# A change to a kernel

A Trainium2 kernel in raw Bass. Each change is traced through the code before it is run; then its result is given, and at the end why.

## The inputs

From the reference program:

~~~python
kernel_name = 'mk_adj_seq_d2_adj_r2_1f9991'
~~~

The reference program's inputs, by name, type and shape:

~~~text
x: float32 [16, 512, 256]
adj: int32 [16, 512, 512]
L0_gnn_Wq: float32 [2, 128, 256]
L0_gnn_bq: float32 [2, 128]
L0_gnn_Wk: float32 [2, 128, 256]
L0_gnn_bk: float32 [2, 128]
L0_gnn_Wc: float32 [2, 256, 256]
L0_gnn_ln_g: float32 [2, 256]
L0_gnn_ln_b: float32 [2, 256]
L1_gnn_Wq: float32 [256, 256]
L1_gnn_bq: float32 [256]
L1_gnn_Wk: float32 [256, 256]
L1_gnn_bk: float32 [256]
L1_gnn_Wv: float32 [256, 256]
L1_gnn_bv: float32 [256]
L1_gnn_Wo: float32 [256, 256]
L1_gnn_bo: float32 [256]
L1_gnn_gamma: float32 [256]
L1_gnn_beta: float32 [256]
~~~

## The kernel

This version passes the check below. Parts that the changes do not touch are left out, as marked.

~~~python
from contextlib import ExitStack
import concourse.bass as bass
from concourse import mybir
P = 128
NB, N, D = 16, 512, 256
F = 128
H, HD = 8, 32
NT = N // P
DC = D // P
LN_EPS = 1e-5
L0_SCALE = float(F) ** -0.5
L1_SCALE = float(HD) ** -0.5
MASKED = -1e30
ALL_MASKED = 1e28
BIG = 3e38
LOOP_SLOTS = [("H", 2, "i"), ("L", 1, "i+1"), ("H", 3, "i"), ("H", 4, "i"), ("H", 5, "i"), ("L", 0, "i+2"),
              ("H", 6, "i"), ("H", 7, "i"), ("H", 0, "i+1"), ("H", 1, "i+1")]
# ... lines 18 to 58 stand in the diff
    ALU, ACT = mybir.AluOpType, mybir.ActivationFunctionType
    x_v = x.rearrange("b (t p) d -> b p t d", p=P)
    adj_v = adj.rearrange("b (t p) k -> b p t k", p=P)
    out_v = out.rearrange("b (t p) d -> b p t d", p=P)
    ctx = ExitStack()
    with ctx:
        def sb(name, shape, dt=fp32):
            return ctx.enter_context(nc.sbuf_tensor(name, shape, dt))
        def sem(name):
            return ctx.enter_context(nc.semaphore(name))
        wq0 = sb("wq0", [P, 2, 2, DC, F], fp32r)
        wk0 = sb("wk0", [P, 2, 2, DC, F], fp32r)
        wc0 = sb("wc0", [P, 2, 2, DC, D], fp32r)
        wq1 = sb("wq1", [P, 2, DC, D], fp32r)
        wk1 = sb("wk1", [P, 2, DC, D], fp32r)
        wv1 = sb("wv1", [P, 2, DC, D], fp32r)
        wo1 = sb("wo1", [P, DC, D])
        bq0 = sb("bq0", [P, 2])
        bk0 = sb("bk0", [P, 2])
        bq1 = sb("bq1", [P, DC])
        bk1 = sb("bk1", [P, DC])
        gain_c = sb("gain_c", [P, 2, DC])
        shift_c = sb("shift_c", [P, 2, DC])
        bx1 = sb("bx1", [P, D])
        bv1 = sb("bv1", [P, D])
# ... lines 84 to 87 left out
        shift_wide = sb("shift_wide", [P, 2, DC, P])
# ... lines 89 to 92 left out
        adj_t = sb("adj_t", [P, NT, N], i32)
        mask_a0 = sb("mask_a0", [P, NT, N], bf16)
# ... lines 95 to 105 left out
        v1 = sb("v1", [P, NT, D])
        pt_h = sb("pt_h", [P, 4, NT, N])
# ... lines 108 to 127 left out
        raw, at = {}, 0
        for name, width in (("wq0", 2 * DC * F), ("wk0", 2 * DC * F), ("wc0", 2 * DC * D),
                            ("wq1", DC * D), ("wk1", DC * D), ("wv1", DC * D)):
            raw[name] = raw_flat[:, at:at + width]
            at += width
        ps_s = [ctx.enter_context(nc.psum_tensor(f"ps_s{n}", [P, N], fp32)) for n in range(2)]
        ps_t = [ctx.enter_context(nc.psum_tensor(f"ps_t{n}", [P, NT, P], fp32)) for n in range(2)]
        ps_j = [[ctx.enter_context(nc.psum_tensor(f"ps_j{a}{h}", [P, N], fp32)) for h in range(2)]
                for a in range(2)]
        bounce = nc.dram_tensor("bounce", [DC, 4, HD, 4, N], fp16).ap()
        weights_in = sem("weights_in")
        ident_zero, ident_in, half_in = sem("ident_zero"), sem("ident_in"), sem("half_in")
        x_in, adj_in = sem("x_in"), sem("adj_in")
        mask0_ready, mask1_ready = sem("mask0_ready"), sem("mask1_ready")
        maskh_ready = [sem(f"maskh{r}_ready") for r in range(NT)]
        scores_done, masked, exps = sem("scores_done"), sem("masked"), sem("exps")
        transposed, copied_act, copied_dve = sem("transposed"), sem("copied_act"), sem("copied_dve")
        done = {j: sem(f"{j}_done") for j in
                ("X", "QK", "AV", "XW", "X2", "Q", "K", "V", "O", "RB", "WO")}
# ... lines 147 to 153 stand in the diff
        bounced = [sem(f"bounced{c}") for c in range(DC)]
        stacked = [sem(f"stacked{c}") for c in range(DC)]
        rinv_ready, r_l_ready = sem("rinv_ready"), sem("r_l_ready")
        sum_f_ready, r_h_ready, r_wide_ready = sem("sum_f_ready"), sem("r_h_ready"), sem("r_wide_ready")
        rb_ready, ot_ready = sem("rb_ready"), sem("ot_ready")
        y_ready = {s: sem(f"y_ready_{s}") for s in "LF"}
        stats_ready = {s: sem(f"stats_ready_{s}") for s in "LF"}
        aggregated = {s: sem(f"aggregated_{s}") for s in "LF"}
        moments_ready = {s: sem(f"moments_ready_{s}") for s in "LF"}
        rstd_ready = {s: sem(f"rstd_ready_{s}") for s in "LF"}
        normed = {s: sem(f"normed_{s}") for s in "LF"}
        gained = {s: sem(f"gained_{s}") for s in "LF"}
        ln_done = {s: sem(f"ln_done_{s}") for s in "LF"}
# ... lines 167 to 189 stand in the diff
            def before_loop_body(i):
                return [("WO", 0, i - 1, 0), ("XW", 1, i + 1, 1)]
            with loop(0, LOOPS) as i:
                walk(block(slots_before(i), named(LOOP_SLOTS, i), jobs=named(LOOP_JOBS, i),
                           last=before_loop_body(i), before=True, after=("H", 2, i + 1)))
            i = LOOPS
            walk(block(slots_before(i), named(TAIL_SLOTS, i), jobs=named(TAIL_JOBS, i),
                       last=before_loop_body(i), before=True))
        class block:
            def __init__(self, q0, slots, pre=(), jobs=(), last=(), before=False, after=None):
                self.q0, self.slots, self.before, self.after = q0, slots, before, after
                self.n = len(slots) * NT
                in_bank = {pair: (name, b, l) for name, pair, b, l in last if pair is not None}
                self.pre, self.jobs = [], {}
                for name, pair, b, l in pre:
                    halves = range(PARTS.get(name, 2))
                    self.pre += [(name, pair, b, l, half, in_bank.get(pair)) for half in halves]
                    in_bank[pair] = (name, b, l)
                for name, pair, b, l, steps in jobs:
                    for half, k in enumerate(steps):
                        self.jobs.setdefault(k, []).append((name, pair, b, l, half, in_bank.get(pair)))
                    in_bank[pair] = (name, b, l)
            def tile(self, k):
                s, r = k // NT, k % NT
                if s < len(self.slots):
                    return (self.q0 + s, r, *self.slots[s])
                return None if self.after is None else (self.q0 + s, r, *self.after)
            def tiles_at(self, k, ahead):
                first = not self.before and k == 0
                ks = range(0 if first else k + ahead, k + ahead + 1)
                return [t for t in map(self.tile, ks) if t is not None]
            def slot_of(self, kind, n, b):
                for s, (kind_, n_, b_) in enumerate(self.slots):
                    same_graph = b is b_ or (isinstance(b, int) and isinstance(b_, int) and b == b_)
                    if (kind_, n_) == (kind, n) and same_graph:
                        return self.q0 + s
                return self.q0 - 1
            def late_jobs(self, k):
                got = list(self.jobs.get(k - 1, ()))
# ... lines 229 to 253 stand in the diff
                             src.rearrange("(c p) e -> p c e", p=P)).then_inc(weights_in, 16)
            for dst, src in ((bq1[:], l1["bq"]), (bk1[:], l1["bk"]),
                             (gain_c[:].rearrange("p l c -> p (l c)"), l0["g_c"]),
                             (shift_c[:].rearrange("p l c -> p (l c)"), l0["b_c"])):
                sp.dma_start(dst, src).then_inc(weights_in, 16)
            for dst, src in ((bv1, l1["bv"]), (bo1, l1["bo"])):
                sp.dma_start(dst[:], src.partition_broadcast(P)).then_inc(weights_in, 16)
            for n, (g, s) in enumerate(((l0["g"][0], l0["b"][0]), (l0["g"][1], l0["b"][1]), (l1["g"], l1["b"]))):
                sp.dma_start(gain[:, n], g.partition_broadcast(P)).then_inc(weights_in, 16)
                sp.dma_start(shift[:, n], s.partition_broadcast(P)).then_inc(weights_in, 16)
            def load_adj(b):
                sp.wait_ge(mask0_ready, b)
                settle(sp)
                sp.dma_start(adj_t[:], adj_v[b]).then_inc(adj_in, 16)
            def load_x(b):
                sp.wait_ge(y_ready["L"], 2 * (2 * (b - 1) + 1))
                settle(sp)
                sp.dma_start(x0[:], x_v[b]).then_inc(x_in, 16)
            def copy_mask1(b):
                if not early(b, 1):
                    for r in range(NT):
                        sp.wait_ge(maskh_ready[r], 16 * b)
                        settle(sp)
                sp.wait_ge(mask0_ready, b + 1)
                settle(sp)
                sp.dma_start(mask_a1[:], mask_a0[:]).then_inc(mask1_ready, 16)
            def copy_maskh(b, tiles, each):
                for r in range(NT):
                    sp.wait_ge(masked, tiles + each * (r + 1))
                    settle(sp)
                    sp.wait_ge(mask1_ready, 16 * (b + 1))
                    settle(sp)
                    sp.dma_start(mask_h[:, r], mask_a1[:, r]).then_inc(maskh_ready[r], 16)
            def stack_parts(c, b, tiles):
                for j in "QK":
                    sp.wait_ge(hi_ready[j], DC * b + c + 1)
                    settle(sp)
                    sp.wait_ge(lo_ready[j], DC * b + c + 1)
                    settle(sp)
                sp.dma_start(bounce[c].rearrange("g d a n -> (g d) a n"), parts[:, c]).then_inc(bounced[c], 16)
                sp.wait_ge(bounced[c], 16 * (b + 1))
                settle(sp)
                if not early(tiles, 1):
                    sp.wait_ge(scores_done, tiles)
# ... lines 298 to 310 left out
            with sp.Fori(0, LOOPS) as i:
                q0 = slots_before(i)
# ... lines 313 to 315 left out
                copy_maskh(i + 1, (q0 + 7) * NT, 1)
                copy_mask1(i + 2)
                stack_parts(1, i + 1, (q0 + 8) * NT)
            q0 = slots_before(LOOPS)
            stack_parts(0, LOOPS + 1, (q0 + 3) * NT)
            copy_maskh(LOOPS + 1, (q0 + 6) * NT, 1)
            stack_parts(1, LOOPS + 1, (q0 + 7) * NT)
        @blk.gpsimd
        def _(pool):
            pool.memset(ident[:], 1.0).then_inc(ident_zero, 1)
            pool.memset(minus_half[:], -0.5).then_inc(half_in, 1)
            pool.wait_ge(ident_zero, 1)
            pool.affine_select(out=ident[:], in_=ident[:], compare_op=ALU.is_equal, fill=0.0, base=0,
# ... lines 329 to 338 stand in the diff
            def rstd_of(s, c):
                pool.wait_ge(moments_ready[s], c + 1)
                pool.tensor_tensor(rstd[s][:], var_eps[s][:], minus_half[:], ALU.pow).then_inc(rstd_ready[s], 1)
            def gain_and_shift(s, c, y, norm, dst):
                g = gain[:, norm:norm + 1, :].to_broadcast([P, NT, D])
                h = shift[:, norm:norm + 1, :].to_broadcast([P, NT, D])
                pool.tensor_tensor(dst[:], y[:], g, ALU.mult).then_inc(gained[s], 1)
                pool.wait_ge(gained[s], c + 1)
                pool.tensor_tensor(dst[:], dst[:], h, ALU.add).then_inc(ln_done[s], 1)
# ... lines 348 to 351 left out
            def residual(b):
                pool.wait_ge(ln_done["L"], 2 * b + 2)
                pool.tensor_tensor(y_f[:], x2[:], bo1[:].unsqueeze(1).to_broadcast([P, NT, D]), ALU.add)\
                    .then_inc(xres_ready, 1)
            def finish(b):
                rstd_of("F", b)
                pool.wait_ge(rstd_ready["F"], b + 1)
                settle(pool)
                for t in range(NT):
                    last = pool.tensor_scalar(y_f[:, t], y_f[:, t], minus_mean["F"][:, t:t + 1],
                                              rstd["F"][:, t:t + 1], ALU.add, ALU.mult)
                last.then_inc(normed["F"], 1)
                pool.wait_ge(normed["F"], b + 1)
                gain_and_shift("F", b, y_f, 2, y_f)
# ... lines 366 to 374 stand in the diff
            with pool.Fori(0, LOOPS) as i:
                residual(i)
                make_mask(i + 2, (slots_before(i) - 2) * NT)
                layer_norm_l0(i + 1, 1, x2)
                layer_norm_l0(i + 2, 0, x1)
                finish(i)
            residual(NB - 2)
            layer_norm_l0(NB - 1, 1, x2)
            finish(NB - 2)
            residual(NB - 1)
            finish(NB - 1)
        @blk.tensor
# ... lines 387 to 392 stand in the diff
                    pe.wait_ge(qk_ready, 2 * (2 * b + l) + half + 1)
                if name == "XW":
                    pe.wait_ge(xw_ready, 2 * (2 * b + l) + half + 1)
                if name == "AV":
                    pe.wait_ge(y_ready["L"], 2 * (2 * b + l) + half + 1)
                if name == "X2":
                    pe.wait_ge(xt2_ready, 2 * b + half + 1)
                if name == "QH":
                    pe.wait_ge(lo_ready["QK"[half]], DC * b + l + 1)
                if name == "V":
                    pe.wait_ge(v_ready, 2 * b + half + 1)
                if name == "OG":
                    pe.wait_ge(rb_ready if half else ot_ready, FIRST + 2 * b + l + 1)
                if name == "WO":
                    pe.wait_ge(y_ready["F"], FIRST + 2 * b + half + 1)
                return ps_j[pair][half]
            def scores(q, r, kind, n, b):
                n_tile = NT * q + r
                if not early(n_tile, 2):
                    pe.wait_ge(masked, n_tile - 1)
# ... lines 413 to 424 left out
            def split_product(dst, lhs, rhs):
                terms = [(a, c, e) for e in range(DC) for a, c in PART_PAIRS]
                for n, (a, c, e) in enumerate(terms):
                    last = pe.matmul(dst, lhs(a, e), rhs(c, e), start=n == 0, stop=n == len(terms) - 1)
                return last
            def transposes(q, r, kind, n, b):
                pe.wait_ge(exps, NT * q + r + 1)
                if not early(NT * q + r, 2):
                    pe.wait_ge(*(copied(q, r - 2) if r >= 2 else copied(q - 1, r + 2)))
                for t in range(NT):
                    last = pe.transpose(ps_t[r % 2][:, t], probs[:, r, t * P:(t + 1) * P], ident[:])
# ... lines 436 to 441 stand in the diff
                    else:
                        pe.wait_ge(normed["L"], 2 * b + 1)
                    src = y_l if l else x0
                    out_bank = bank(pair, half, before)
                    for t in range(NT):
                        last = pe.transpose(out_bank[:, t * P:(t + 1) * P], src[:, t, half * P:(half + 1) * P], ident[:])
                    last.then_inc(done["X"], 1)
                if name == "X2":
                    pe.wait_ge(normed["L"], 2 * b + 2)
                    out_bank = bank(pair, half, before)
                    for t in range(NT):
                        last = pe.transpose(out_bank[:, t * P:(t + 1) * P], y_l[:, t, half * P:(half + 1) * P], ident[:])
# ... lines 454 to 459 stand in the diff
                    last.then_inc(done["QK"], 1)
                if name == "AV":
                    r = half
                    pe.wait_ge(*copied(blk_.slot_of("L", l, b), r))
                    if r == 0:
                        pe.wait_ge(xw_ready, 2 * L + 2)
                    out_bank = bank(pair, r // 2, before if r % 2 == 0 else None)
                    for t in range(NT):
                        last = pe.matmul(out_bank[:, (r % 2) * D:(r % 2 + 1) * D], pt_l[:, t, r * P:(r + 1) * P],
                                         xw[:, l, t], start=t == 0, stop=t == NT - 1)
                    last.then_inc(done["AV"], 1)
                if name == "XW":
                    pe.wait_ge(xt_ready, 2 * L + 2)
                    out_bank = bank(pair, half, before)
# ... lines 474 to 477 left out
                    last.then_inc(done["XW"], 1)
                if name == "QH":
                    pe.wait_ge(xt2_ready, 2 * b + 2)
                    out_bank = bank(pair, half, before)
                    w = (wq1, wk1)[half]
                    last = split_product(out_bank[:], lambda a, c: w[:, a, c, l * P:(l + 1) * P],
                                         lambda a, c: xt2[:, a, c])
                    last.then_inc(done["QK"[half]], 1)
                if name == "V":
                    pe.wait_ge(xt2_ready, 2 * b + 2)
                    out_bank = bank(pair, half, before)
                    for t in range(2):
                        at = (2 * half + t) * P
                        last = split_product(out_bank[:, t * D:(t + 1) * D],
                                             lambda a, c: xt2[:, a, c, at:at + P], lambda a, c: wv1[:, a, c])
# ... lines 493 to 508 stand in the diff
                        pe.wait_ge(r_wide_ready, 2 * b + g + 1)
                        out_bank = bank(pair, 1, before)
                        for t in range(NT):
                            last = pe.transpose(out_bank[:, t * P:(t + 1) * P],
                                                r_wide[:, t].rearrange("p h d -> p (h d)"), ident[:])
                        last.then_inc(done["RB"], 1)
                if name == "WO":
                    pe.wait_ge(ot_ready, FIRST + 2 * b + 2)
                    out_bank = bank(pair, half, before)
                    for t in range(2):
                        at = (2 * half + t) * P
                        for g in range(2):
                            last = pe.matmul(out_bank[:, t * D:(t + 1) * D], ot[:, g, at:at + P], wo1[:, g],
                                             start=g == 0, stop=g == 1)
                    last.then_inc(done["WO"], 1)
            def walk(b_):
                for j in b_.pre:
                    job(*j, b_)
                for k in range(b_.n):
                    ahead = b_.tiles_at(k, AHEAD)
                    if k == 0 and not b_.before:
                        for t in ahead:
                            scores(*t)
                        ahead = []
                    transposes(*b_.tile(k))
                    for t in ahead:
# ... lines 535 to 561 stand in the diff
            def exp(q, r, kind, n, b):
                tile = NT * q + r
                act.wait_ge(masked, tile + 1)
                if not early(tile, 4):
# ... lines 566 to 569 left out
            def copy_tile(q, r, kind, n, b):
                act.wait_ge(transposed, NT * q + r + 1)
                dst = (pt_l if kind == "L" else pt_h[:, n % 4])[:, :, r * P:(r + 1) * P]
                act.activation(dst, ps_t[r % 2][:], ACT.Copy).then_inc(copied_act, 1)
            def job(name, pair, b, l, half, before, blk_):
                L = 2 * b + l
# ... lines 576 to 581 stand in the diff
                if name == "X2":
                    act.wait_ge(done["X2"], 2 * b + half + 1)
                    act.activation(xt2[:, 0, half], bank, ACT.Copy).then_inc(xt2_hi, 1)
                if name == "QK":
                    act.wait_ge(done["QK"], 2 * L + half + 1)
                    dst, bias = ((qt0, bq0), (kt0, bk0))[half]
                    act.activation(dst[:, 0], bank, ACT.Identity, bias=bias[:, l:l + 1]).then_inc(qk_hi, 1)
                if name == "XW" and l == 0:
                    act.wait_ge(done["XW"], 2 * L + half + 1)
                    act.activation(xw[:, 0, 2 * half:2 * half + 2].rearrange("p t e -> p (t e)"), bank, ACT.Copy)\
                        .then_inc(xw_ready, 1)
                if name == "QH":
                    act.wait_ge(done["QK"[half]], DC * b + l + 1)
                    if not early(b, 1):
                        act.wait_ge(bounced[l], 16 * b)
# ... lines 597 to 603 stand in the diff
                    act.activation(rb[:], ps_j[pair][1][:], ACT.Copy).then_inc(rb_ready, 1)
            def walk(b_):
                for j in b_.pre:
                    job(*j, b_)
                for k in range(b_.n):
                    for t in b_.tiles_at(k, 1):
                        exp(*t)
                    copy_now(b_, k)
                    for j in b_.late_jobs(k):
# ... lines 613 to 625 stand in the diff
            def mask(q, r, kind, n, b):
                tile = NT * q + r
                dve.wait_ge(scores_done, tile + 1)
                if not early(tile, 4):
                    dve.wait_ge(exps, tile - 3)
                if kind == "L":
                    if r == 0:
                        dve.wait_ge(*((mask1_ready, 16 * (b + 1)) if n else (mask0_ready, b + 1)))
                    m, nm, scale = (mask_a0, mask_a1)[n], nm_l, L0_SCALE
# ... lines 635 to 639 left out
                dve.tensor_tensor_reduce(out=masked_s[:, r], in0=ps_s[r % 2][:], in1=m[:, r], scale=-scale,
                                         scalar=BIG, op0=ALU.add, op1=ALU.min,
                                         accum_out=nm[:, n, r:r + 1]).then_inc(masked, 1)
            def copy_tile(q, r, kind, n, b):
                dve.wait_ge(transposed, NT * q + r + 1)
                dst = (pt_l if kind == "L" else pt_h[:, n % 4])[:, :, r * P:(r + 1) * P]
                dve.tensor_copy(dst, ps_t[r % 2][:]).then_inc(copied_dve, 1)
            def statistics(s, c, y, half):
                dve.wait_ge(y_ready[s], (FIRST if s == "F" else 0) + 2 * c + half + 1)
# ... lines 649 to 651 left out
                if half == 1:
# ... lines 653 to 656 left out
                    last.then_inc(aggregated[s], 1)
                    dve.wait_ge(aggregated[s], c + 1)
                    dve.tensor_scalar(minus_mean[s][:], moments[s][:, :, 0], -1.0, None, ALU.mult)
                    dve.tensor_scalar(var_eps[s][:], moments[s][:, :, 1], LN_EPS, None, ALU.add)\
# ... lines 661 to 668 stand in the diff
                        last = dve.tensor_scalar(y_l[:, t], y_l[:, t], minus_mean["L"][:, t:t + 1],
                                                 rstd["L"][:, t:t + 1], ALU.add, ALU.mult)
                    last.then_inc(normed["L"], 1)
                    return
                if name == "R":
                    g = l
                    G = 2 * b + g
                    dve.wait_ge(exps, NT * (blk_.slot_of("H", 4 * g + 3, b) + 1))
                    heads = slice(4 * g, 4 * g + 4)
                    dve.scalar_tensor_tensor(sum_f[:], nm_h[:, heads], ALL_MASKED, sum_h[:, heads],
                                             ALU.is_lt, ALU.mult).then_inc(sum_f_ready, 1)
# ... lines 680 to 682 left out
                    dve.wait_ge(done["RB"], FIRST + G)
# ... lines 684 to 687 left out
                bank = ps_j[pair][half % 2][:]
# ... lines 689 to 696 left out
                if name == "QK":
                    dve.wait_ge(qk_hi, 2 * L + half + 1)
                    dst, bias = ((qt0, bq0), (kt0, bk0))[half]
                    dve.scalar_tensor_tensor(dst[:, 1], bank, bias[:, l:l + 1], dst[:, 0].bitcast(fp32),
                                             ALU.add, ALU.subtract).then_inc(qk_ready, 1)
                if name == "XW" and l == 1:
                    dve.wait_ge(done["XW"], 2 * L + half + 1)
                    dve.tensor_tensor(xw[:, 1, nts], two, bx1[:].unsqueeze(1).to_broadcast([P, 2, D]), ALU.add)\
                        .then_inc(xw_ready, 1)
                if name == "AV" and half % 2 == 1:
                    if half == 1:
                        dve.wait_ge(done["AV"], NT * L + 2)
                        dve.reciprocal(rinv_l[:], sum_l[:, l]).then_inc(rinv_ready, 1)
                        dve.wait_ge(rinv_ready, L + 1)
                        dve.scalar_tensor_tensor(r_l[:], nm_l[:, l], ALL_MASKED, rinv_l[:], ALU.is_lt,
                                                 ALU.mult).then_inc(r_l_ready, 1)
# ... lines 713 to 719 left out
                    dve.wait_ge(done["AV"], NT * L + half + 1)
                    src = x1 if l else x0
                    for t in range(2):
                        nt = half - 1 + t
                        last = dve.scalar_tensor_tensor(y_l[:, nt], ps_j[pair][half // 2][:, t * D:(t + 1) * D],
                                                        r_l[:, nt:nt + 1], src[:, nt], ALU.mult, ALU.add)
                    last.then_inc(y_ready["L"], 1)
                    statistics("L", L, y_l, half // 2)
                if name == "QH":
                    j = "QK"[half]
                    dve.wait_ge(hi_ready[j], DC * b + l + 1)
                    bias = (bq1, bk1)[half]
                    dve.scalar_tensor_tensor(parts[:, l, 2 * half + 1], bank, bias[:, l:l + 1],
                                             parts[:, l, 2 * half], ALU.add, ALU.subtract)\
                        .then_inc(lo_ready[j], 1)
                if name == "V":
# ... lines 736 to 744 stand in the diff
                    dve.wait_ge(done["WO"], 2 * b + half + 1)
                    dve.wait_ge(xres_ready, b + 1)
# ... lines 747 to 790 stand in the diff
    import concourse.bacc as _bacc
    from concourse import mybir as _mybir
    from concourse.bass_utils import run_bass_kernel_spmd as _run
    nc = _bacc.Bacc("TRN2", target_bir_lowering=False, num_devices=1)
# ... lines 795 to 803 left out
    l0 = {
# ... lines 805 to 830 left out
~~~

## The check

Each version is built for the chip and then run in the instruction-level simulator with its race detector on. The run must end, and the outputs must be finite and agree with the reference within bounds. A version can fail by a data race, a semaphore race, a deadlock, NaN or inf, wrong values, a read of memory that it has not written, or a refusal by the build. The simulator fills memory that was never written with NaN and refuses most reads of bytes that still belong to an earlier tile. The race detector takes semaphore waits and drains, with what follows from them, as order. Queue order serves between TensorE's matmuls and transposes, except in the row-tile case below; on another engine it does not order a compute instruction's write after an earlier compute instruction's read, whatever the distance. It also counts as data races, when nothing orders them, two engines on one PSUM bank and 32-partition quadrant, reads included; two matmuls from different row tiles of one tiling mode into one bank and quadrant; and two Pool instructions in which different Q7 cores both read or both write the same 16 partitions, the cores being counted from each operand's start partition. A wait on an engine's compute instruction covers its earlier compute instructions. Most reads of SBUF or PSUM bytes last written under another tensor's name are refused, padding included.

## Change 1, to the kernel above

~~~diff
--- before.py
+++ after.py
@@ -18,41 +18,41 @@
 LOOPS = NB - 2
 TAIL_SLOTS = ([("H", 2, "i"), ("L", 1, "i+1")] + [("H", h, "i") for h in range(3, 8)]
               + [("H", h, "i+1") for h in range(8)])
-PRO_SLOTS = [("L", 0, 1), ("H", 0, 0), ("H", 1, 0)]
 AHEAD = 3
 LOOP_JOBS = [
     ("V", 1, "i", 0, (0, 1)), ("X", 0, "i+2", 0, (2, 2)), ("QK", 1, "i+2", 0, (4, 5)),
-    ("AV", 0, "i+1", 1, (6, 7, 8, 9)), ("R", None, "i", 0, (11,)), ("OG", 1, "i", 0, (10, 11, 12, 13, 14)),
+    ("AV", 0, "i+1", 1, (6, 7, 8, 9)), ("R", None, "i", 0, (11,)), ("OG", 1, "i", 0, (11, 13, 14)),
     ("N", None, "i+1", 1, (11,)), ("X2", 0, "i+1", 0, (14, 14)),
     ("XW", 0, "i+2", 0, (16, 17)), ("QH", 0, "i+1", 0, (19, 20)),
     ("AV", 1, "i+2", 0, (22, 23, 24, 25)), ("N", None, "i+2", 0, (27,)), ("QH", 0, "i+1", 1, (27, 28)),
-    ("R", None, "i", 1, (31,)), ("OG", 0, "i", 1, (30, 31, 32, 33, 34)),
+    ("R", None, "i", 1, (31,)), ("OG", 0, "i", 1, (31, 33, 34)),
     ("X", 1, "i+2", 1, (30, 30)), ("QK", 1, "i+2", 1, (32, 33)), ("XW", 1, "i+2", 1, (35, 36)),
     ("WO", 0, "i", 0, (37, 38)),
 ]
-PRO_BLOCK_JOBS = [
-    ("AV", 0, 1, 0, (2, 3, 4, 5)), ("N", None, 1, 0, (7,)),
-    ("X", 1, 1, 1, (9, 9)), ("QK", 0, 1, 1, (11, 11)), ("XW", 1, 1, 1, (11, 11)),
-]
-PRO_JOBS = [
-    [("X", 0, 0, 0), ("QK", 1, 0, 0), ("XW", 0, 0, 0)],
-    [("AV", 1, 0, 0), ("N", None, 0, 0), ("X", 0, 0, 1), ("QK", 1, 0, 1), ("XW", 0, 0, 1)],
-    [("X", 1, 1, 0), ("AV", 0, 0, 1), ("QK", 1, 1, 0), ("XW", 0, 1, 0), ("N", None, 0, 1),
-     ("X2", 1, 0, 0), ("QH", 0, 0, 0), ("QH", 1, 0, 1)],
+PRO_BLOCKS = [
+    ([("L", 0, 0)], [("X", 0, 0, 0), ("QK", 1, 0, 0)],
+     [("XW", 0, 0, 0, (0, 0)), ("W", 1, 0, 0, (1,)), ("AV", 0, 0, 0, (2, 3, 3, 3)), ("N", None, 0, 0, (3,))]),
+    ([("L", 1, 0)], [("X", 1, 0, 1), ("QK", 0, 0, 1)],
+     [("XW", 1, 0, 1, (0, 0)), ("X", 0, 1, 0, (1, 1)), ("QK", 1, 1, 0, (2, 2)),
+      ("AV", 0, 0, 1, (2, 3, 3, 3)), ("XW", 1, 1, 0, (3, 3)), ("N", None, 0, 1, (3,))]),
+    ([("L", 0, 1)], [],
+     [("X2", 0, 0, 0, (0, 0)), ("QH", 1, 0, 0, (1, 1)), ("QH", 0, 0, 1, (2, 2)),
+      ("AV", 1, 1, 0, (2, 3, 3, 3)), ("N", None, 1, 0, (3,))]),
+    ([("H", 0, 0), ("H", 1, 0)], [],
+     [("X", 0, 1, 1, (0, 0)), ("QK", 0, 1, 1, (2, 3)), ("XW", 1, 1, 1, (4, 5))]),
 ]
 TAIL_JOBS = [
     ("V", 1, "i", 0, (0, 1)),
-    ("AV", 0, "i+1", 1, (6, 7, 8, 9)), ("R", None, "i", 0, (11,)), ("OG", 1, "i", 0, (10, 11, 12, 13, 14)),
+    ("AV", 0, "i+1", 1, (6, 7, 8, 9)), ("R", None, "i", 0, (11,)), ("OG", 1, "i", 0, (11, 13, 14)),
     ("N", None, "i+1", 1, (11,)), ("X2", 0, "i+1", 0, (13, 13)),
     ("QH", 0, "i+1", 0, (15, 16)), ("QH", 0, "i+1", 1, (18, 19)),
-    ("R", None, "i", 1, (27,)), ("OG", 1, "i", 1, (26, 27, 28, 29, 30)),
+    ("R", None, "i", 1, (27,)), ("OG", 1, "i", 1, (27, 29, 30)),
     ("V", 0, "i+1", 0, (31, 32)), ("WO", 1, "i", 0, (33, 34)),
-    ("R", None, "i+1", 0, (43,)), ("OG", 0, "i+1", 0, (42, 43, 44, 45, 46)),
-    ("R", None, "i+1", 1, (58,)), ("OG", 0, "i+1", 1, (58, 59, 59, 59, 59)), ("WO", 1, "i+1", 0, (59, 59)),
+    ("R", None, "i+1", 0, (43,)), ("OG", 0, "i+1", 0, (43, 45, 46)),
+    ("R", None, "i+1", 1, (58,)), ("OG", 0, "i+1", 1, (59, 59, 59)), ("WO", 1, "i+1", 0, (59, 59)),
 ]
-PARTS = {"AV": 4, "OG": 5, "R": 1, "N": 1}
-DVE_TILE = 3
-LAST_ACT_TILE = 2
+PARTS = {"AV": 4, "OG": 3, "R": 1, "N": 1, "W": 1}
+DVE_TILES, LAST_DVE_TILES = (3,), (1, 3)
 def graph_attention(nc, x, adj, l0, l1, out):
     fp32, fp16, bf16, i32 = mybir.dt.float32, mybir.dt.float16, mybir.dt.bfloat16, mybir.dt.int32
     fp32r = mybir.dt.float32r
@@ -147,7 +147,8 @@
         xt_hi, qk_hi, xt2_hi = sem("xt_hi"), sem("qk_hi"), sem("xt2_hi")
         xt_ready, qk_ready, xw_ready = sem("xt_ready"), sem("qk_ready"), sem("xw_ready")
         xt2_ready, v_ready = sem("xt2_ready"), sem("v_ready")
-        weights0_in, bias_sums, bias_ready = sem("weights0_in"), sem("bias_sums"), sem("bias_ready")
+        weights0_in, wide_ready = sem("weights0_in"), sem("wide_ready")
+        bias_sums, bias_ready = sem("bias_sums"), sem("bias_ready")
         scaled, weights_hi, weights_ready = sem("scaled"), sem("weights_hi"), sem("weights_ready")
         hi_ready = {j: sem(f"{j}_hi_ready") for j in "QK"}
         lo_ready = {j: sem(f"{j}_lo_ready") for j in "QK"}
@@ -167,23 +168,31 @@
         xres_ready, out_stored = sem("xres_ready"), sem("out_stored")
         waits_passed = sem("waits_passed")
         FIRST = 2
-        N_WEIGHTS0_IN = 2 + 2
-        N_WEIGHTS_IN = 5 + 4 + 2 + 2 * 3
+        N_WEIGHTS0_IN = 3 + 2
+        N_WEIGHTS_IN = 4 + 4 + 2 + 2 * 3
         def slots_before(i):
-            return 2 + len(PRO_SLOTS) + len(LOOP_SLOTS) * i
+            return sum(len(slots) for slots, _, _ in PRO_BLOCKS) + len(LOOP_SLOTS) * i
+        LAST_SLOTS = slots_before(LOOPS) + len(TAIL_SLOTS) - H
+        def by_dve(q, r):
+            return r in (LAST_DVE_TILES if isinstance(q, int) and q >= LAST_SLOTS else DVE_TILES)
         def copied(q, r):
-            if r == DVE_TILE:
-                return copied_dve, q + 1
-            return copied_act, q * (NT - 1) + r + 1
+            mine = [t for t in range(NT) if by_dve(q, t) == by_dve(q, r)]
+            before = q * (len(DVE_TILES) if by_dve(q, r) else NT - len(DVE_TILES))
+            if isinstance(q, int) and q >= LAST_SLOTS:
+                more = (q - LAST_SLOTS) * (len(LAST_DVE_TILES) - len(DVE_TILES))
+                before += more if by_dve(q, r) else -more
+            return copied_dve if by_dve(q, r) else copied_act, before + mine.index(r) + 1
         def early(count, n):
             return isinstance(count, int) and count < n
         def settle(eng):
             eng.sem_inc(waits_passed, 1)
         def program(walk, loop):
-            first, second, third = PRO_JOBS
-            walk(block(0, [("L", 0, 0)], pre=first))
-            walk(block(1, [("L", 1, 0)], pre=second, last=first))
-            walk(block(2, PRO_SLOTS, pre=third, jobs=PRO_BLOCK_JOBS, last=second, after=("H", 2, 0)))
+            q, last = 0, []
+            for n, (slots, pre, jobs) in enumerate(PRO_BLOCKS):
+                after = ("H", 2, 0) if n == len(PRO_BLOCKS) - 1 else None
+                walk(block(q, slots, pre=pre, jobs=jobs, last=last, after=after))
+                q += len(slots)
+                last += [row[:4] for row in (*pre, *jobs)]
             def named(rows, i):
                 graph_of = {"i": i, "i+1": i + 1, "i+2": i + 2}
                 return [tuple(graph_of.get(v, v) if isinstance(v, str) else v for v in row) for row in rows]
@@ -229,25 +238,25 @@
                 return got + (list(self.jobs.get(k, ())) if k >= self.n - 1 else [])
         PART_PAIRS = ((0, 0), (0, 1), (1, 0))
         split_weights = [
-            ("wq0", lambda a: wq0[:, a].rearrange("p l c f -> p (l c f)")),
-            ("wk0", lambda a: wk0[:, a].rearrange("p l c f -> p (l c f)")),
-            ("wc0", lambda a: wc0[:, a].rearrange("p l c f -> p (l c f)")),
-            ("wq1", lambda a: wq1[:, a].rearrange("p c f -> p (c f)")),
-            ("wk1", lambda a: wk1[:, a].rearrange("p c f -> p (c f)")),
-            ("wv1", lambda a: wv1[:, a].rearrange("p c f -> p (c f)")),
+            [(raw["wq0"][:, l * DC * F:(l + 1) * DC * F], lambda a, l=l: wq0[:, a, l].rearrange("p c f -> p (c f)")),
+             (raw["wk0"][:, l * DC * F:(l + 1) * DC * F], lambda a, l=l: wk0[:, a, l].rearrange("p c f -> p (c f)")),
+             (raw["wc0"][:, l * DC * D:(l + 1) * DC * D], lambda a, l=l: wc0[:, a, l].rearrange("p c f -> p (c f)"))]
+            for l in range(2)]
+        split_weights[1] += [
+            (raw["wq1"], lambda a: wq1[:, a].rearrange("p c f -> p (c f)")),
+            (raw["wk1"], lambda a: wk1[:, a].rearrange("p c f -> p (c f)")),
+            (raw["wv1"], lambda a: wv1[:, a].rearrange("p c f -> p (c f)")),
         ]
         blk = ctx.enter_context(nc.Block())
         @blk.sync
         def _(sp):
             sp.dma_start(x0[:], x_v[0]).then_inc(x_in, 16)
-            sp.dma_start(adj_t[:], adj_v[0]).then_inc(adj_in, 16)
-            for name, src in (("wq0", l0["Wq"]), ("wk0", l0["Wk"])):
+            for name, src in (("wq0", l0["Wq"]), ("wk0", l0["Wk"]), ("wc0", l0["Wc"])):
                 sp.dma_start(raw[name].rearrange("p (l c f) -> p l c f", l=2, c=DC),
                              src.rearrange("l (c p) f -> p l c f", p=P)).then_inc(weights0_in, 16)
             for dst, src in ((bq0, l0["bq"]), (bk0, l0["bk"])):
                 sp.dma_start(dst[:], src).then_inc(weights0_in, 16)
-            sp.dma_start(raw["wc0"].rearrange("p (l c f) -> p l c f", l=2, c=DC),
-                         l0["Wc"].rearrange("l (c p) f -> p l c f", p=P)).then_inc(weights_in, 16)
+            sp.dma_start(adj_t[:], adj_v[0]).then_inc(adj_in, 16)
             for dst, src in ((raw["wq1"], l1["Wq"]), (raw["wk1"], l1["Wk"]), (raw["wv1"], l1["Wv"]),
                              (wo1[:].rearrange("p c e -> p (c e)"), l1["Wo"])):
                 sp.dma_start(dst.rearrange("p (c e) -> p c e", c=DC),
@@ -329,10 +338,8 @@
                                pattern=[[-1, P]], channel_multiplier=1).then_inc(ident_in, 1)
             def make_mask(b, tiles):
                 pool.wait_ge(adj_in, 16 * (b + 1))
-                if not early(tiles, 1):
-                    pool.wait_ge(masked, tiles)
-                if not early(b, 1):
-                    pool.wait_ge(mask1_ready, 16 * b)
+                pool.wait_ge(masked, tiles)
+                pool.wait_ge(mask1_ready, 16 * b)
                 settle(pool)
                 pool.tensor_scalar(mask_a0[:], adj_t[:], 0.0, MASKED, ALU.is_equal, ALU.mult)\
                     .then_inc(mask0_ready, 1)
@@ -366,9 +373,7 @@
                 pool.wait_ge(ln_done["F"], b + 1)
                 pool.dma_start(out_v[b], y_f[:]).then_inc(out_stored, 16)
                 pool.wait_ge(out_stored, 16 * (b + 1))
-            make_mask(0, 0)
             pool.wait_ge(weights_in, 16 * N_WEIGHTS_IN)
-            make_mask(1, NT)
             layer_norm_l0(0, 0, x1)
             layer_norm_l0(0, 1, x2)
             layer_norm_l0(1, 0, x1)
@@ -387,6 +392,8 @@
         def _(pe):
             def bank(pair, half, before):
                 name, b, l = before or (None, None, None)
+                if name == "W":
+                    pe.wait_ge(bias_ready, 1)
                 if name == "X":
                     pe.wait_ge(xt_ready, 2 * (2 * b + l) + half + 1)
                 if name == "QK":
@@ -436,6 +443,25 @@
                 last.then_inc(transposed, 1)
             def job(name, pair, b, l, half, before, blk_):
                 L = 2 * b + l
+                if name == "W":
+                    def shift_through(n, w, c0, shift_n):
+                        for c in range(DC):
+                            pe.matmul(ps_j[pair][1][:, n:n + 1], w(c)[:, c0:c0 + P], shift_c[:, shift_n, c:c + 1],
+                                      start=c == 0, stop=c == DC - 1)
+                    bank(pair, 0, before)
+                    bank(pair, 1, before)
+                    pe.wait_ge(weights_in, 16 * N_WEIGHTS_IN)
+                    pe.wait_ge(wide_ready, 1)
+                    for n, w in enumerate((raw["wc0"][:, DC * D:], raw["wv1"])):
+                        for c in range(DC):
+                            pe.matmul(ps_j[pair][0][:, n * D:(n + 1) * D], shift_wide[:, n, c],
+                                      w[:, c * D:(c + 1) * D], start=c == 0, stop=c == DC - 1)
+                    for n, raw_n in enumerate(("wq0", "wk0")):
+                        shift_through(n, lambda c: raw[raw_n][:, (DC + c) * F:(DC + c + 1) * F], 0, 0)
+                    for n, raw_n in enumerate(("wq1", "wk1")):
+                        for g in range(DC):
+                            shift_through(2 + 2 * n + g, lambda c: raw[raw_n][:, c * D:(c + 1) * D], g * P, 1)
+                    pe.sem_inc(bias_sums, 1)
                 if name == "X":
                     if l == 0:
                         pe.wait_ge(x_in, 16 * (b + 1))
@@ -454,6 +480,8 @@
                     last.then_inc(done["X2"], 1)
                 if name == "QK":
                     pe.wait_ge(xt_ready, 2 * L + 2)
+                    if early(L, 2) and half == 0:
+                        pe.wait_ge(weights_ready, L + 1)
                     out_bank = bank(pair, half, before)
                     w = (wq0, wk0)[half]
                     last = split_product(out_bank[:], lambda a, c: w[:, a, l, c], lambda a, c: xt[:, a, c])
@@ -493,16 +521,17 @@
                     last.then_inc(done["V"], 1)
                 if name == "OG":
                     g, r = l, half
-                    if r < NT:
-                        pe.wait_ge(*copied(blk_.slot_of("H", 4 * g + 3, b), r))
+                    if r < 2:
+                        for tile in range(2 * r, 2 * r + 2):
+                            pe.wait_ge(*copied(blk_.slot_of("H", 4 * g + 3, b), tile))
                         if r == 0:
                             pe.wait_ge(v_ready, 2 * b + 2)
                         out_bank = bank(pair, 0, before if r == 0 else None)
                         for t in range(NT):
                             for h in range(4):
                                 col = (4 * g + h) * HD
-                                last = pe.matmul(out_bank[h * HD:(h + 1) * HD, r * P:(r + 1) * P],
-                                                 v1[:, t, col:col + HD], pt_h[:, h, t, r * P:(r + 1) * P],
+                                last = pe.matmul(out_bank[h * HD:(h + 1) * HD, 2 * r * P:2 * (r + 1) * P],
+                                                 v1[:, t, col:col + HD], pt_h[:, h, t, 2 * r * P:2 * (r + 1) * P],
                                                  start=t == 0, stop=t == NT - 1)
                         last.then_inc(done["O"], 1)
                     else:
@@ -535,27 +564,8 @@
                         scores(*t)
                     for j in b_.jobs.get(k, ()):
                         job(*j, b_)
-            def shift_through(n, w, c0, shift_n):
-                for c in range(DC):
-                    pe.matmul(ps_j[1][1][:, n:n + 1], w(c)[:, c0:c0 + P], shift_c[:, shift_n, c:c + 1],
-                              start=c == 0, stop=c == DC - 1)
             pe.sem_inc(done["RB"], FIRST)
             pe.wait_ge(ident_in, 1)
-            pe.wait_ge(weights0_in, 16 * N_WEIGHTS0_IN)
-            pe.wait_ge(weights_in, 16 * N_WEIGHTS_IN)
-            pe.wait_ge(bias_ready, 1)
-            for n, name in enumerate(("wq0", "wk0")):
-                shift_through(n, lambda c: raw[name][:, (DC + c) * F:(DC + c + 1) * F], 0, 0)
-            for n, name in enumerate(("wq1", "wk1")):
-                for half in range(DC):
-                    shift_through(2 + 2 * n + half, lambda c: raw[name][:, c * D:(c + 1) * D], half * P, 1)
-            for n, w in enumerate((raw["wc0"][:, DC * D:], raw["wv1"])):
-                for c in range(DC):
-                    last = pe.matmul(ps_j[1][0][:, n * D:(n + 1) * D], shift_wide[:, n, c], w[:, c * D:(c + 1) * D],
-                                     start=c == 0, stop=c == DC - 1)
-            last.then_inc(bias_sums, 1)
-            pe.wait_ge(bias_ready, 2)
-            pe.wait_ge(weights_ready, 1)
             program(walk, pe.Fori)
         @blk.scalar
         def _(act):
@@ -576,6 +586,10 @@
                 if pair is None:
                     return
                 bank = ps_j[pair][half % 2][:]
+                if name == "W":
+                    act.wait_ge(scaled, 1)
+                    for full, part in split_weights[1]:
+                        act.activation(part(0), full, ACT.Copy).then_inc(weights_hi, 1)
                 if name == "X":
                     act.wait_ge(done["X"], 2 * L + half + 1)
                     act.activation(xt[:, 0, half], bank, ACT.Copy).then_inc(xt_hi, 1)
@@ -597,7 +611,7 @@
                     bias = (bq1, bk1)[half]
                     act.activation(parts[:, l, 2 * half], bank, ACT.Identity, bias=bias[:, l:l + 1])\
                         .then_inc(hi_ready["QK"[half]], 1)
-                if name == "OG" and half == NT:
+                if name == "OG" and half == 2:
                     g = l
                     act.wait_ge(done["RB"], FIRST + 2 * b + g + 1)
                     act.wait_ge(ot_ready, FIRST + 2 * b + g)
@@ -613,13 +627,12 @@
                         job(*j, b_)
             def copy_now(b_, k):
                 t = b_.tile(k)
-                if t[1] != DVE_TILE:
+                if not by_dve(*t[:2]):
                     copy_tile(*t)
             act.sem_inc(rb_ready, FIRST)
-            act.wait_ge(scaled, 1)
-            for n, (name, w) in enumerate(split_weights):
-                act.activation(w(0), raw[name], ACT.Copy).then_inc(weights_hi, 1)
-            act.wait_ge(weights_ready, 1)
+            act.wait_ge(weights0_in, 16 * N_WEIGHTS0_IN)
+            for full, part in split_weights[0]:
+                act.activation(part(0), full, ACT.Copy).then_inc(weights_hi, 1)
             program(walk, act.Fori)
         @blk.vector
         def _(dve):
@@ -661,8 +674,41 @@
                         .then_inc(moments_ready[s], 1)
             def low_part(dst, full, high, ready):
                 dve.tensor_tensor(dst, full, high, ALU.subtract).then_inc(ready, 1)
+            def low_weights(n):
+                for m, (full, part) in enumerate(split_weights[n]):
+                    dve.wait_ge(weights_hi, n * len(split_weights[0]) + m + 1)
+                    last = dve.tensor_tensor(part(1), full, part(0).bitcast(fp32), ALU.subtract)
+                last.then_inc(weights_ready, 1)
+            def make_mask(b):
+                dve.wait_ge(adj_in, 16 * (b + 1))
+                if b:
+                    dve.wait_ge(mask1_ready, 16 * b)
+                dve.tensor_scalar(mask_a0[:], adj_t[:], 0.0, MASKED, ALU.is_equal, ALU.mult)\
+                    .then_inc(mask0_ready, 1)
             def job(name, pair, b, l, half, before, blk_):
                 L = 2 * b + l
+                if name == "W":
+                    dve.wait_ge(weights_in, 16 * N_WEIGHTS_IN)
+                    dve.tensor_copy(shift_wide[:], shift_c[:].unsqueeze(3).to_broadcast([P, 2, DC, P]))\
+                        .then_inc(wide_ready, 1)
+                    dve.wait_ge(bias_sums, 1)
+                    sums, wide_sums = ps_j[pair][1], ps_j[pair][0]
+                    dve.tensor_tensor(bq0[:, 1:2], bq0[:, 1:2], sums[:, 0:1], ALU.add)
+                    dve.tensor_tensor(bk0[:, 1:2], bk0[:, 1:2], sums[:, 1:2], ALU.add)
+                    dve.tensor_tensor(bq1[:], bq1[:], sums[:, 2:4], ALU.add)
+                    dve.tensor_tensor(bk1[:], bk1[:], sums[:, 4:6], ALU.add)
+                    dve.tensor_copy(bx1[:], wide_sums[:, 0:D])
+                    dve.tensor_tensor(bv1[:], bv1[:], wide_sums[:, D:2 * D], ALU.add).then_inc(bias_ready, 1)
+                    for c in range(DC):
+                        for raw_n, width in (("wq0", F), ("wk0", F), ("wc0", D)):
+                            w = raw[raw_n][:, (DC + c) * width:(DC + c + 1) * width]
+                            dve.tensor_scalar(w, w, gain_c[:, 0, c:c + 1], None, ALU.mult)
+                        for raw_n in ("wq1", "wk1", "wv1"):
+                            w = raw[raw_n][:, c * D:(c + 1) * D]
+                            last = dve.tensor_scalar(w, w, gain_c[:, 1, c:c + 1], None, ALU.mult)
+                    last.then_inc(scaled, 1)
+                    low_weights(1)
+                    return
                 if name == "N":
                     dve.wait_ge(rstd_ready["L"], L + 1)
                     for t in range(NT):
@@ -736,9 +782,9 @@
                     dve.wait_ge(done["V"], 2 * b + half + 1)
                     dve.tensor_tensor(v1[:, nts], two, bv1[:].unsqueeze(1).to_broadcast([P, 2, D]), ALU.add)\
                         .then_inc(v_ready, 1)
-                if name == "OG" and half == NT:
+                if name == "OG" and half == 2:
                     g = l
-                    dve.wait_ge(done["O"], NT * (2 * b + g + 1))
+                    dve.wait_ge(done["O"], 2 * (2 * b + g + 1))
                     dve.wait_ge(rb_ready, FIRST + 2 * b + g + 1)
                     dve.tensor_tensor(ot[:, g], ps_j[pair][0][:], rb[:], ALU.mult).then_inc(ot_ready, 1)
                 if name == "WO":
@@ -747,44 +793,23 @@
                     dve.tensor_tensor(y_f[:, nts], two, y_f[:, nts], ALU.add).then_inc(y_ready["F"], 1)
                     statistics("F", b, y_f, half)
             def walk(b_):
+                if isinstance(b_.q0, int) and b_.q0 == 1:
+                    make_mask(1)
                 for j in b_.pre:
                     job(*j, b_)
                 for k in range(b_.n):
                     for t in b_.tiles_at(k, 2):
                         mask(*t)
                     t = b_.tile(k)
-                    if t[1] == DVE_TILE:
+                    if by_dve(*t[:2]):
                         copy_tile(*t)
                     for j in b_.late_jobs(k):
                         job(*j, b_)
             dve.sem_inc(y_ready["F"], FIRST)
             dve.sem_inc(ot_ready, FIRST)
             dve.wait_ge(weights0_in, 16 * N_WEIGHTS0_IN)
-            dve.wait_ge(weights_in, 16 * N_WEIGHTS_IN)
-            dve.tensor_copy(shift_wide[:], shift_c[:].unsqueeze(3).to_broadcast([P, 2, DC, P]))\
-                .then_inc(bias_ready, 1)
-            dve.wait_ge(bias_sums, 1)
-            sums = ps_j[1][1]
-            dve.tensor_tensor(bq0[:, 1:2], bq0[:, 1:2], sums[:, 0:1], ALU.add)
-            dve.tensor_tensor(bk0[:, 1:2], bk0[:, 1:2], sums[:, 1:2], ALU.add)
-            dve.tensor_tensor(bq1[:], bq1[:], sums[:, 2:4], ALU.add)
-            dve.tensor_tensor(bk1[:], bk1[:], sums[:, 4:6], ALU.add)
-            dve.tensor_copy(bx1[:], ps_j[1][0][:, 0:D])
-            dve.tensor_tensor(bv1[:], bv1[:], ps_j[1][0][:, D:2 * D], ALU.add).then_inc(bias_ready, 1)
-            for c in range(DC):
-                for name in ("wq0", "wk0"):
-                    w = raw[name][:, (DC + c) * F:(DC + c + 1) * F]
-                    dve.tensor_scalar(w, w, gain_c[:, 0, c:c + 1], None, ALU.mult)
-                w = raw["wc0"][:, (DC + c) * D:(DC + c + 1) * D]
-                dve.tensor_scalar(w, w, gain_c[:, 0, c:c + 1], None, ALU.mult)
-                for name in ("wq1", "wk1", "wv1"):
-                    w = raw[name][:, c * D:(c + 1) * D]
-                    last = dve.tensor_scalar(w, w, gain_c[:, 1, c:c + 1], None, ALU.mult)
-            last.then_inc(scaled, 1)
-            for n, (name, w) in enumerate(split_weights):
-                dve.wait_ge(weights_hi, n + 1)
-                last = dve.tensor_tensor(w(1), raw[name], w(0).bitcast(fp32), ALU.subtract)
-            last.then_inc(weights_ready, 1)
+            low_weights(0)
+            make_mask(0)
             program(walk, dve.Fori)
 def kernel(**inputs):
     import numpy as _np
~~~

### Trace

1. Hunks in order.
- Constants: `PRO_BLOCKS` (four blocks) replaces three prologue lists; a new job "W" sits on `ps_j` pair 1; OG goes from 5 parts to 3; `DVE_TILES`, `LAST_DVE_TILES`.
- Semaphores: `wide_ready` is added; the weight counts become 5 and 16.
- `slots_before`, `by_dve`, `copied`, `program`: tile counts and prologue walk.
- `split_weights`: two groups, l=0 and the rest. SP: `wc0` loads earlier, adjacency later.
- Pool: loses `make_mask(0)` and `make_mask(1)`; the `early` guards go.
- PE: bank wait for "W", the W job, a weight wait in QK, OG in 256-column halves, old start-up removed.
- ACT: the l=0 parts first, the others in W. DVE: `low_weights`, `make_mask`, W, tile choice.

2. DMA counts. `weights0_in`: three weights and two biases, 5. `weights_in`: 4+4+2+6 = 16. Both match.

3. Slots. The blocks hold 1+1+1+2 = 5 slots, as 2+3 did before, in the order L00, L10, L01, H00, H10. Tail slots begin at 145, and `LAST_SLOTS` = 145+15-8 = 152. Does `copied` count right there? For q=153, r=1: 153 + 1 + 0 + 1 = 155. By hand, 152 + 2 + 1 = 155. On ACT for q=153, r=0: 459 - 1 + 1 = 459; by hand 456 + 2 + 1 = 459. Right. For q=152, r<2, `copied(q - 1, r + 2)` uses the old split, also right.

4. OG. Half 0 reads columns 0:256 of `pt_h`, half 1 columns 256:512. Can the next head group overwrite them early? In the loop H3 is k=8..11 and H4 is k=12..15. Half 0 is at k=11, before `transposes` of k=12 on PE. Half 1 is at k=13, before `transposes` of k=14, whose copy writes r=2. The copies wait on `transposed`, so the reads come first. H7 (28..31; jobs 31, 33, 34) and the tail (27, 29, 30 and 43, 45, 46) have the same spacing. The last group runs all three parts at 59. `done["O"]` gets two increments per group, and DVE waits `2 * (2 * b + g + 1)`. Each output is 256 fp32 columns in one bank. Four heads use four quadrants, and each half's group closes before the next half's `start`. Closed.

5. Prologue banks. Block 0: XW pair 0 follows X, W pair 1 follows QK(0,0) (`qk_ready` 1 and 2), AV pair 0 follows XW. Block 1: X(0,1) pair 1 follows W, so it waits `bias_ready` 1; QK(0,1) pair 0 follows AV(0,0). Block 2: X2 pair 0 follows AV(0,1); QH pair 1 follows XW(1,0). Block 3: X pair 0 follows QH(0,1), `lo_ready` 2; XW pair 1 follows AV(1,0). The prologue ends with QK(1,1) on pair 0 and XW(1,1) on pair 1. The loop's table names `("XW", 1, i + 1, 1)` and, for pair 0, a trivial WO at i=0. Whether the scores of L1 wait on `qk_ready` before X at k=2 is in left-out lines; the pass with the old prologue ended on the same two jobs.

6. Does block 0 deadlock at W? PE reaches W at k=1 and waits `wide_ready`. DVE handles W at its k=2, after masks 0..3. Those need scores 0..3, which PE issued at k=0. DVE sets `wide_ready`, waits `bias_sums`, then sets `scaled`. ACT's W at k=2 waits `scaled` after copying tile 2; PE transposes tile 2 without waiting on DVE's scaling. `low_weights(1)` waits `weights_hi` 4..9, and ACT supplies six more. No cycle in the printed lines.

7. Masks on DVE. `make_mask(1)` overwrites `mask_a0`, which DVE itself read for slot 0, and DVE queue order does not cover a write after a read. Does a wait? DVE's copy of tile 3 waited `transposed` 4, which follows `exps` 4, which follows `masked` 4. The DMA's read is covered by `mask1_ready` 16. The wait for `adj_in` 32 needs SP to issue `load_adj(1)`; the order of those SP lines is left out, so it is not judged. Pool's `make_mask(2)` waits `masked` 12 and `mask1_ready` 32, after both DVE increments of `mask0_ready`.

8. Weights. The l=0 part is not scaled, as the scaling touches only `DC + c`, so splitting it first is right. QK(0,0) waits `weights_ready` 1 and QK(0,1) waits 2. `bx1` is read by DVE after `done["XW"]`, which follows PE's wait on `bias_ready`. `xw_ready` alternates between ACT and DVE, but the AV before the next XW on PE waited for both halves. Closed.

9. W's completion signal. The old code had `last.then_inc(bias_sums, 1)` on the final matmul. The new code issues wide sums into `ps_j[1][0]`, then twelve one-column matmuls through `shift_through` into `ps_j[1][1]`, then `pe.sem_inc(bias_sums, 1)`. No matmul in the job carries an increment. Does the standalone increment mean the matmuls are complete? The Trainium skill's PSUM page separates engine instructions from sequencer-only ones (nops, semaphore operations). It says the sequencer waits only until earlier instructions are dispatched, so a trailing increment can fire with a matmul in flight. A drain would serve, but none is written. The other `sem_inc` calls printed are initial counts and `settle`; none of them publishes a result.

10. What relies on it? DVE does `dve.wait_ge(bias_sums, 1)`, then reads `sums[:, 0:1]` through `sums[:, 4:6]` and `wide_sums` from the banks PE was writing, and scales `raw` in place, which the matmuls read. Is there another order? Between `wide_ready` and these reads DVE waits on nothing else. `done["XW"]` comes from matmuls ahead of W, and `transposed` 4 is waited on only later, at DVE's k=3. PE's next completion, `transposed` 3, is consumed by ACT, not by DVE before these reads. So only the bare increment stands between PE writes and DVE reads in one bank and quadrant. The rule that a wait on an engine's compute instruction covers its earlier compute instructions does not help if the increment is a sequencer instruction, as that page classes it.

11. Weighing. Counts, banks, OG halves and the masks close as far as the printed lines go. The bare `sem_inc` is met in the first block, and it leaves PSUM reads and the in-place writes of `raw` unordered against PE. A race on `ps_j[1]` is the forecast. The doubt is whether the simulator treats this increment as following the matmuls.

Verdict before the run: it fails with a data race (chance of passing: 24 in 100).

### Result

The version failed with a data race.

~~~text
PsumBankConflict: PSUM bank conflict (core 0): DVE READ(ps_j11) and the earlier PE WRITE(ps_j11) both use PSUM bank 7, partitions 0-31, and nothing orders them: the earlier instruction is PE instruction #80 and engine DVE is only synchronized with PE instructions through #32.
Prior Instruction I-588 :  PE Matmult out=[dt.float32@ps_j11_set+5:[[512, 128], [1, 1]]] in=[dt.float32@shift_c_set+3:[[4, 128], [1, 1]], dt.float32@pt_h_set+2944:[[8192, 128], [1, 128]]] start_tensor_calc=False stop_tensor_calc=True tile_size=(128, 128) tile_position=(0, 0) 
Current Instruction I-3741 : DVE TensorTensor wait:S[bias_sums]>=1 out=[dt.float32@bq0_set+1:[[2, 128], [1, 1]]] in=[dt.float32@bq0_set+1:[[2, 128], [1, 1]], dt.float32@ps_j11_set:[[512, 128], [1, 1]]] op=AluOpType.add 
~~~

## Trying a fix

Step 9 found this fault and step 10 its reader: I-3741 waits `bias_sums` but knows PE only through #32, while I-588, #80, writes `ps_j11`. The final shift matmul must carry the increment, covering PE's earlier ones. Other printed `sem_inc` calls publish no result.

~~~diff
--- before.py
+++ after.py
@@ -447,6 +447,7 @@
                     def shift_through(n, w, c0, shift_n):
                         for c in range(DC):
-                            pe.matmul(ps_j[pair][1][:, n:n + 1], w(c)[:, c0:c0 + P], shift_c[:, shift_n, c:c + 1],
-                                      start=c == 0, stop=c == DC - 1)
+                            done_mm = pe.matmul(ps_j[pair][1][:, n:n + 1], w(c)[:, c0:c0 + P],
+                                                shift_c[:, shift_n, c:c + 1], start=c == 0, stop=c == DC - 1)
+                        return done_mm
                     bank(pair, 0, before)
                     bank(pair, 1, before)
@@ -461,6 +462,6 @@
                     for n, raw_n in enumerate(("wq1", "wk1")):
                         for g in range(DC):
-                            shift_through(2 + 2 * n + g, lambda c: raw[raw_n][:, c * D:(c + 1) * D], g * P, 1)
-                    pe.sem_inc(bias_sums, 1)
+                            last = shift_through(2 + 2 * n + g, lambda c: raw[raw_n][:, c * D:(c + 1) * D], g * P, 1)
+                    last.then_inc(bias_sums, 1)
                 if name == "X":
                     if l == 0:
~~~

The increment now comes with completion of the last one-column matmul, so DVE's wait covers the wide sums, all shift columns and the reads of `raw` before they are scaled in place. The count stays one, and no wait is added, so no new cycle arises. The remaining risk is a second fault hidden behind this early stop: the order of SP loads in left-out lines, or a hazard in the reordered prologue. The printed waits found there close. Chance of passing: 80 in 100.

The patched version passed the check.

The run confirms that completion of the last shift matmul gives DVE the order it lacked, and no second fault hidden behind the first showed in the simulator; the patched version was not run on a chip. The patch cures the fault with the same single increment, gives up no part of the change and adds no wait. The two edits work only together. Another place would be a drain on PE that carries the increment, which was not tried.

## Why change 1 failed

The deciding rule comes from the Trainium skill's PSUM page: a semaphore operation runs on the sequencer, which waits only until earlier instructions are dispatched, so without a PE wait or drain before it that covers the matmuls, the increment must sit on an engine instruction, here the last matmul, or on a drain. Before the change, `last.then_inc(bias_sums, 1)` on the final start-up matmul kept it.

The results could be wrong on a chip too: by that page the increment can fire with a matmul in flight, and a PE write with a DVE read in one bank and quadrant at the same time raises `PSUM_COLLISION`, with wrong data mostly read.

The trace in hindsight. Steps 9 and 10 decided it, and both hold: the lost completion increment, then the search for any other order between PE's sums and DVE's reads. The run settles the doubt in step 11: the checker does not take the bare `sem_inc` as following the matmuls.

Recounted: 5 and 16 weight loads, 5 prologue slots, `LAST_SLOTS` 152, and for q=153 the counts 155 and 459; twelve one-column matmuls, six columns of two.

Steps 5 and 7 left points open on left-out lines (the L1 scores' wait, SP's order of `load_adj(1)`); the patched version keeps those parts, so they did not fail under the check.

To carry over. When start-up code is moved into a job, check that each semaphore that tells a consumer of finished matmuls is still incremented by `then_inc` on the last producing matmul, on a later PE engine instruction or on a drain, or else behind a PE wait or drain that covers those matmuls, since a standalone `sem_inc` on the same queue without such a wait or drain before it does not signal that earlier matmuls are complete.
